# A change to a kernel

A Trainium2 kernel in raw Bass. Each change is traced through the code before it is run; then its result is given, and at the end why.

## The inputs

The reference program's inputs, by name, type and shape:

~~~text
L0_attn_x: float32 [2, 2048, 256]
L0_attn_w_attn: float32 [256, 768]
L0_attn_w_proj: float32 [256, 256]
L0_attn_lambda_q1: float32 [8]
L0_attn_lambda_q2: float32 [8]
L0_attn_lambda_k1: float32 [8]
L0_attn_lambda_k2: float32 [8]
L0_attn_gamma: float32 [16]
L0_ffn_gate_w: float32 [8, 256]
L0_ffn_beta: float32 [8]
L0_ffn_gate_proj_w: float32 [8, 256, 512]
L0_ffn_up_proj_w: float32 [8, 256, 512]
L0_ffn_down_proj_w: float32 [8, 512, 256]
L0_ffn_shared_gate_w: float32 [1, 256, 512]
L0_ffn_shared_up_w: float32 [1, 256, 512]
L0_ffn_shared_down_w: float32 [1, 512, 256]
L1_attn_in_proj_w: float32 [1024, 256]
L1_attn_conv_w: float32 [512, 1, 4]
L1_attn_conv_b: float32 [512]
L1_attn_x_proj_w: float32 [48, 512]
L1_attn_dt_proj_w: float32 [512, 16]
L1_attn_dt_proj_b: float32 [512]
L1_attn_A_log: float32 [512, 16]
L1_attn_D_skip: float32 [512]
L1_attn_out_proj_w: float32 [256, 512]
L1_ffn_k0: bool [512, 1024]
L1_ffn_k1: bool [1024, 1024]
L1_ffn_k2: bool [1024, 256]
L1_ffn_s0: float32 []
L1_ffn_s1: float32 []
L1_ffn_s2: float32 []
~~~

## The kernel

This version passes the check below. Parts that the changes do not touch are left out, as marked.

~~~python
import numpy as np
import concourse.bass as bass
from concourse import mybir
from contextlib import ExitStack
F32 = mybir.dt.float32
BF16 = mybir.dt.bfloat16
F16 = mybir.dt.float16
U32 = mybir.dt.uint32
U8 = mybir.dt.uint8
ACT = mybir.ActivationFunctionType
ALU = mybir.AluOpType
AX = mybir.AxisListType
P = 128
BATCH, T, D = 2, 2048, 256
N = BATCH * T
BLK = 512
NBLK = N // BLK
BPB = T // BLK
# ... lines 19 to 26 left out
CREDIT = 1
# ... lines 28 to 34 left out
CT = DI // P
NS = 16
NTAP = 4
# ... lines 38 to 49 left out
    def __init__(self, eng, sem, per_turn=0):
        self.eng, self.sem, self.per, self.n, self.base = eng, sem, per_turn, 0, 0
# ... lines 52 to 63 left out
def phase_norm_qkv(nc, io, keep, dram):
    with ExitStack() as ctx:
        sb = lambda name, shape, dt=F32: ctx.enter_context(nc.sbuf_tensor(name, shape, dt))
        ps = lambda name, shape, dt=F32: ctx.enter_context(nc.psum_tensor(name, shape, dt))
        sems = []
        sem = lambda name: credited(ctx, nc, sems, name)
# ... lines 70 to 79 left out
        before = sb("before", [P, P])
# ... lines 81 to 136 left out
        consts = sem("a_consts")
# ... lines 138 to 155 left out
        def _(sp):
# ... lines 157 to 163 left out
            def stores(b, q):
                blk = b * BPB + q
# ... lines 166 to 172 left out
            with sp.Fori(0, BATCH) as b:
                with sp.Fori(0, BPB) as q:
                    blk = b * BPB + q
# ... lines 176 to 191 left out
        def _(pool):
# ... lines 193 to 205 left out
            pool.affine_select(out=before[:], in_=before[:], compare_op=ALU.is_gt, fill=0.0, base=0,
                               pattern=[[1, P]], channel_multiplier=-1).then_inc(consts, 1)
# ... lines 208 to 217 left out
        def _(dve):
# ... lines 219 to 223 left out
            with dve.Fori(0, NBLK) as blk:
# ... lines 225 to 233 left out
                dve.tensor_scalar(rstd[:], mv[:, :, 1], EPS, None, ALU.add).then_inc(stats_ready, 1)
# ... lines 235 to 246 left out
                c.after(dve.tensor_tensor(sel[:], psL[:], beta[:].unsqueeze(1).to_broadcast([P, TPB, E]), ALU.add))
# ... lines 248 to 263 left out
                c.after(dve.tensor_tensor(both[:], hot[:, 0], hot[:, 1], ALU.add))
                for j in range(TPB):
                    ins = dve.tensor_tensor(seen[:, j + 1], seen[:, j], both[:, j], ALU.add)
# ... lines 267 to 280 left out
                c.after(dve.tensor_tensor(place[:], psK[:], region[:].unsqueeze(1).to_broadcast([P, TPB, E]), ALU.add))
# ... lines 282 to 287 left out
                c.after(dve.tensor_reduce(picked[:].rearrange("p w k j -> p (w k j)"),
                                          pick[:].rearrange("p w k j e -> p (w k j) e"), AX.X, ALU.add))
# ... lines 290 to 303 left out
            c.mark(dve.tensor_tensor(tail_f[:], count[:], region[:], ALU.add))
# ... lines 305 to 308 left out
            c.after(dve.tensor_reduce(tiles[:], wide[:, :, 0:NT], AX.X, ALU.add))
# ... lines 310 to 313 left out
            c.after(dve.tensor_reduce(ends[:], wide2[:, :, 0:E], AX.X, ALU.add))
            c.after(dve.tensor_tensor(starts[:], ends[:], tiles[:], ALU.subtract))
            c.after(dve.scalar_tensor_tensor(out=shift[:], in0=starts[:], scalar=-float(P), in1=region[:],
                                             op0=ALU.mult, op1=ALU.add))
# ... lines 318 to 323 left out
            c.after(dve.tensor_reduce(table_f[:, 0, NT:TT], wide2[:].rearrange("p e t -> p t e"), AX.X, ALU.add))
            c.after(dve.scalar_tensor_tensor(out=wide2[:], in0=routed, scalar=float(P),
                                             in1=shift[:].unsqueeze(2).to_broadcast([P, E, RT]),
                                             op0=ALU.mult, op1=ALU.add))
            c.after(dve.tensor_tensor(wide2[:], wide[:], wide2[:], ALU.mult))
            c.mark(dve.tensor_reduce(table_f[:, 1, NT:TT], wide2[:].rearrange("p e t -> p t e"), AX.X, ALU.add))
            c.mark(dve.memset(table_f[:, 0, 0:NT], float(E)))
            c.mark(dve.tensor_scalar(table_f[:, 1, 0:NT], iota_m, float(E * REG), None, ALU.add))
# ... lines 332 to 336 left out
            c.after(dve.tensor_reduce(yshift[:], pickall, AX.X, ALU.add))
            c.after(dve.tensor_tensor(yslot_f[:], keep["slot"][:].rearrange("p b k -> p (b k)"), yshift[:],
                                      ALU.subtract))
            c.after(dve.tensor_scalar(keep["yslot"][:].rearrange("p b k -> p (b k)"), yslot_f[:], float(N), None,
                                      ALU.add))
        @block.scalar
        def _(act):
# ... lines 344 to 351 left out
            act.copy(gateT[:].rearrange("p k e -> p (k e)"), psL[:, 0:KD, :].rearrange("p k e -> p (k e)"))\
               .then_inc(gateT_ready, 1)
            with act.Fori(0, BATCH) as b:
                with act.Fori(0, BPB) as q:
                    blk = b * BPB + q
# ... lines 357 to 361 left out
                    for k in range(KD):
                        ins = act.copy(xnT[:, k], psT[:, k])
# ... lines 364 to 374 left out
                    act.copy(keep["v"][:, b, :, bass.ds(q * TPB, TPB), :].rearrange("p h j d -> p j h d"),
                             psV[:].rearrange("p j (h d) -> p j h d", h=HEADS)).then_inc(v_free, 1)
        @block.tensor
        def _(pe):
            pe.wait_ge(w_in, 48 + CREDIT)
            pe.wait_ge(consts, 1 + CREDIT)
# ... lines 381 to 423 left out
def phase_experts(nc, io, keep, dram):
    with ExitStack() as ctx:
        sb = lambda name, shape, dt=F32: ctx.enter_context(nc.sbuf_tensor(name, shape, dt))
        ps = lambda name, shape, dt=F32: ctx.enter_context(nc.psum_tensor(name, shape, dt))
        sems = []
        sem = lambda name: credited(ctx, nc, sems, name)
# ... lines 430 to 444 left out
        gu_done, sg_ready, h_ready = sem("m_gu_done"), sem("m_sg_ready"), sem("m_h_ready")
# ... lines 446 to 486 left out
        def _(act):
            def step(i, s):
                if known(i, 0):
                    act.wait_ge(gu_done, i + 1 + CREDIT)
                    if known(i, 2):
                        act.wait_ge(h_ready, i - 1 + CREDIT)
                    act.activation(sg[:, s], psG[:, s], ACT.Silu).then_inc(sg_ready, 1)
                if known(i - 1, 0):
# ... lines 495 to 497 left out
                    act.copy(hT[:, 1 - s].rearrange("p m t -> p (m t)"), psH[:, 1 - s].rearrange("p m t -> p (m t)"))\
# ... lines 499 to 501 left out
        def _(dve):
            def step(i, s):
# ... lines 504 to 508 left out
                if known(i, 0):
# ... lines 510 to 512 left out
                    dve.tensor_tensor(h[:, s], sg[:, s], psU[:, s], ALU.mult).then_inc(h_ready, 1)
# ... lines 514 to 520 left out
        def _(pe):
# ... lines 522 to 529 left out
            def step(i, s):
                if known(i, 0):
                    e = pe.value_load(at(keep["table"][0:1, 0], i), min_val=0, max_val=E)
                    pe.wait_ge(xT_ready, i + 1 + CREDIT)
                    if known(i, 2):
                        pe.wait_ge(h_ready, i - 1 + CREDIT)
# ... lines 536 to 551 left out
                if known(i - 1, 0):
                    pe.wait_ge(h_ready, i + CREDIT)
# ... lines 554 to 559 left out
def score_steps():
    out = []
    for c in range(BPB):
# ... lines 563 to 570 left out
def phase_attention(nc, io, keep, dram):
    with ExitStack() as ctx:
        sb = lambda name, shape, dt=F32: ctx.enter_context(nc.sbuf_tensor(name, shape, dt))
        ps = lambda name, shape, dt=F32: ctx.enter_context(nc.psum_tensor(name, shape, dt))
        sems = []
        sem = lambda name: credited(ctx, nc, sems, name)
        STEPS, ITEMS = score_steps(), max_items()
# ... lines 578 to 582 left out
        LAG = 4
# ... lines 584 to 588 left out
        LAST = [max(k for k, s in enumerate(STEPS) if s[0] == c) for c in range(BPB)]
# ... lines 590 to 597 left out
        pmax = sb("pmax", [P, 2, ST_T, BPB])
# ... lines 599 to 648 left out
        def place_items():
# ... lines 650 to 652 left out
            for x, cost in enumerate(costs):
                at = (done + cost / 2) / sum(costs) - AHEAD
                done += cost
                k, where = 0, (at if at >= 0 else at + 1) * sum(spans)
                while sum(spans[:k + 1]) < where:
# ... lines 658 to 663 left out
        START = [("max", 0, x) for x in range(NITEM)] + [("turn", 0, 0)]
        START += [("max", 1, x) for k in range(NSTEP) for x in EARLY[k]]
        def fills_at(g):
# ... lines 667 to 674 left out
            for m in (n - 1, n):
                for c in range(BPB):
# ... lines 677 to 679 left out
        FILLS = [fills_at(g) for g in range(END)]
        PLACE = {fill: at for at, fill in enumerate(START + [x for fills in FILLS for x in fills])}
        def freed(eng, fill):
            at = PLACE[fill]
# ... lines 684 to 687 left out
        def sums_at(g, lag):
            return [(m, c) for m in (g // NSTEP - 1, g // NSTEP) for c in range(BPB)
# ... lines 690 to 726 left out
        def _(pool):
# ... lines 728 to 779 left out
            for g in range(END):
# ... lines 781 to 787 left out
                for m, c in sums_at(g, POST):
                    if c == BPB - 1:
                        combine(m)
        @block.scalar
        def _(act):
# ... lines 793 to 800 left out
            def copy_sum(n, c):
                act.wait_ge(pv_done, NSTEP * n + LAST[c] + 1 + CREDIT)
                act.copy(ov[c % 2][:], psV[:]).then_inc(ov_ready, 1)
            def copy_fold(n, c):
                at = PLACE[("fold", n, c)]
# ... lines 806 to 808 left out
                act.copy(o[:, n % 2, TPB * c:TPB * c + TPB].rearrange("p i a d -> p (i a d)"),
                         psR[at % BANKS][:, 0:TPB * 2 * OC]).then_inc(ring_free[at % BANKS], 1)
            def copy_max(n):
                at = PLACE[("turn", n, 0)]
                act.wait_ge(ring_full, at + 1 + CREDIT)
                act.wait_ge(mpart_ready, n + CREDIT)
                act.copy(mT[:], psR[at % BANKS][0:2 * ST_T, 0:P]).then_inc(ring_free[at % BANKS], 1)
# ... lines 816 to 827 left out
        def _(dve):
# ... lines 829 to 832 left out
            lc.after(dve.tensor_reduce(lam_s[:], lam_w[:], AX.X, ALU.add))
            dve.wait_ge(lam_exp, 1 + CREDIT)
            lc.after(dve.tensor_tensor(lam[:, 0:1], lam_e[:, 0:1], lam_e[:, 1:2], ALU.subtract))
            dve.tensor_scalar(lam[:, 1:2], lam[:, 0:1], LAMBDA_INIT, None, ALU.add).then_inc(lam_ready, 1)
# ... lines 837 to 844 left out
            def take_max(n, x):
                a, i, ch, w = ITEMS[x]
                at = PLACE[("max", n, x)]
# ... lines 848 to 858 left out
            def weights(n):
                freed(dve, ("fold", n, BPB - 1))
# ... lines 861 to 871 left out
            for g in range(END):
                fills(FILLS[g])
                for n, c in sums_at(g, POST):
                    if c == BPB - 1:
                        weights(n)
        @block.tensor
        def _(pe):
            pe.wait_ge(masks, 7 + CREDIT)
            def take(fill):
                at = PLACE[fill]
# ... lines 882 to 899 left out
            def fold_sum(n, c):
                pe.wait_ge(ov_ready, BPB * n + c + 1 + CREDIT)
# ... lines 902 to 927 left out
            def value_products(g):
# ... lines 929 to 933 left out
                if st == 0:
                    pe.wait_ge(v_ready, n + 1 + CREDIT)
                    pe.wait_ge(ov_ready, BPB * n + c + CREDIT)
# ... lines 937 to 950 left out
def phase_project(nc, io, keep, dram):
    with ExitStack() as ctx:
        sb = lambda name, shape, dt=F32: ctx.enter_context(nc.sbuf_tensor(name, shape, dt))
        ps = lambda name, shape, dt=F32: ctx.enter_context(nc.psum_tensor(name, shape, dt))
        sems = []
        sem = lambda name: credited(ctx, nc, sems, name)
# ... lines 957 to 1028 left out
        def _(pool):
            pool.memset(pcarry[:], 0.0).then_inc(pool_set, 1)
            pool.wait_ge(pool_set, 1 + CREDIT)
            with pool.Fori(0, NBLK) as blk:
# ... lines 1033 to 1042 left out
                pool.tensor_tensor(xf[:], x[:], f[:], ALU.add).then_inc(xf_ready, 1)
        @block.scalar
        def _(act):
# ... lines 1046 to 1048 left out
            def copy_heads(n):
                act.wait_ge(yT_done, n + 1 + CREDIT)
                act.wait_ge(o_done, n + CREDIT)
                for k in range(KD):
                    ins = act.copy(yT[:, k], psT[:, k])
# ... lines 1054 to 1056 left out
            with act.Fori(0, NBLK) as blk:
# ... lines 1058 to 1063 left out
                for k in range(KD):
                    ins = act.copy(xnT[:, k], psN[:, k])
# ... lines 1066 to 1070 left out
        def _(dve):
# ... lines 1072 to 1080 left out
            def heads_of(n):
                m = n % NBLK
                b, q = m // BPB, m % BPB
# ... lines 1084 to 1086 left out
            def head_squares(n):
# ... lines 1088 to 1091 left out
                c.after(dve.tensor_reduce(ss[:], sq[:], AX.X, ALU.add))
                dve.tensor_scalar(var[:], ss[:], 1.0 / VD, EPS, ALU.mult, ALU.add).then_inc(var_ready, 1)
# ... lines 1094 to 1106 left out
            with dve.Fori(0, NBLK) as blk:
# ... lines 1108 to 1114 left out
                for k in range(2):
                    for j in range(TPB):
                        c.mark(dve.scalar_tensor_tensor(out=xf[:, j], in0=routed[:, k, j],
                                                        scalar=weight[:, k, j:j + 1], in1=xf[:, j],
                                                        op0=ALU.mult, op1=ALU.add))
# ... lines 1120 to 1123 left out
                dve.tensor_tensor(x1[:], psO[:], xf[:], ALU.add).then_inc(x1_ready, 1)
# ... lines 1125 to 1132 left out
                dve.tensor_scalar(vare[:], mv[:, :, 1], EPS, None, ALU.add).then_inc(vare_ready, 1)
# ... lines 1134 to 1168 left out
def phase_state_space(nc, io, keep, dram, out):
    with ExitStack() as ctx:
        sb = lambda name, shape, dt=F32: ctx.enter_context(nc.sbuf_tensor(name, shape, dt))
        ps = lambda name, shape, dt=F32: ctx.enter_context(nc.psum_tensor(name, shape, dt))
        sems = []
        sem = lambda name: credited(ctx, nc, sems, name)
# ... lines 1175 to 1177 left out
        UNITS = NS * CT
        LOADS = 25
        HALO = NTAP - 1
        PAIR = CT // 2
        SEG = NS * PAIR
        AR, HR, CR, LAG = 4, 3, 6, 2
# ... lines 1184 to 1187 left out
        conv_w = sb("conv_w", [P, CT, NTAP])
# ... lines 1189 to 1193 left out
        sgn = sb("sgn", [P, 3])
        mag = sb("mag", [P, 3])
        fac = sb("fac", [P, 4])
        w0 = sb("w0", [P, KD, F1], F16)
        w1 = sb("w1", [P, FT, F1], F16)
        w2 = sb("w2", [P, FT, D], F16)
        pick = sb("pick", [3 * 2 * NS, 2 * NS], BF16)
        xT = sb("xT_s", [P, KD, BLK])
        xh = sb("xh", [P, KD, BLK], F16)
        xl = sb("xl", [P, KD, BLK], F16)
        x1 = sb("x1_s", [P, TPB, D])
        xc = sb("xc", [P, CT, HALO + BLK])
        cv = sb("cv", [P, CT, BLK])
        sz = sb("sz", [P, 2, CT, BLK])
        xs = sb("xs", [P, 2, CT, BLK])
        xdt = sb("xdt", [RANK, BLK])
        bc = sb("bc", [3 * 2 * NS, 2, BLK], BF16)
        bc_rest = sb("bc_rest", [2 * NS, BLK])
        bc_mid = sb("bc_mid", [2 * NS, BLK], BF16)
        dt_ = sb("dt", [P, 2, CT, BLK])
        dtx = sb("dtx", [P, 2, CT, BLK])
        crep = sb("crep", [P, 2, BLK])
        a = sb("a", [P, AR, BLK])
        h = sb("h_d", [P, HR, BLK])
        hc = sb("hc", [P, CR, BLK])
        state = sb("state", [P, CT, NS])
        f1h = sb("f1h", [P, FT, BLK], F16)
        f1l = sb("f1l", [P, FT, BLK], F16)
# ... lines 1222 to 1227 stand in the diff
        w_dt = cv[:, 1, 0:CT * RANK].rearrange("p (c r) -> p c r", c=CT)
        k0 = f1l[:].rearrange("p k t -> p (k t)").bitcast(U8)[:, 0:2 * KD * F1].rearrange("p (k f) -> p k f", f=F1)
        k2 = f2l[:].rearrange("p k t -> p (k t)").bitcast(U8)[:, 0:FT * D].rearrange("p (k f) -> p k f", f=D)
        kd = f1h[:].rearrange("p (k f) t -> p k (f t)", k=4)[:, 0:KD]
        k1 = f2h[:].rearrange("p k t -> p (k t)").bitcast(U8).rearrange("p (k f) -> p k f", k=FT)
        psY = [ps(f"psYd{i}", [P, BLK]) for i in range(PAIR)]
        psU = [ps(f"psU{i}", [P, BLK]) for i in range(2)]
        psX = [ps(f"psX{i}", [P, BLK]) for i in range(2)]
        psW = [ps(f"psW{s}", [P, BLK]) for s in range(2)]
        weights = sem("d_weights")
        consts = sem("d_consts")
        wt_full = sem("d_wt_full")
        wt_free = sem("d_wt_free")
        a_exp_ready = sem("d_a_exp")
        wchain = sem("d_wchain")
        w_ready = sem("d_w_ready")
        x_in = sem("d_x_in")
        x1_in = sem("d_x1_in")
        xh_ready = sem("d_xh_ready")
        xl_ready = sem("d_xl_ready")
        full = [sem(f"d_full{s}") for s in range(2)]
# ... lines 1249 to 1254 stand in the diff
        bc_cut = sem("d_bc_cut")
        bc_ready = sem("d_bc_ready")
        xchain = sem("d_xchain")
        xs_ready = sem("d_xs_ready")
        ab_ready = sem("d_ab_ready")
        ex_ready = sem("d_ex_ready")
        ln_ready = sem("d_ln_ready")
        dt_ready = sem("d_dt_ready")
        dtx_ready = sem("d_dtx_ready")
        b_full = sem("d_b_full")
        c_full = sem("d_c_full")
        crep_ready = sem("d_crep_ready")
        u_ready = sem("d_u_ready")
        a_ready = sem("d_a_ready")
        h_ready = sem("d_h_ready")
        hc_ready = sem("d_hc_ready")
        y_added = sem("d_y_added")
        state_zero = sem("d_state_zero")
        high_ready = sem("d_high_ready")
        yg_ready = sem("d_yg_ready")
        ys_ready = sem("d_ys_ready")
        out_sent = sem("d_out_sent")
        block = ctx.enter_context(nc.Block())
        OPS = {"xz": KD, "xd": CT, "dt": 1, "l1": 2 * KD, "l2": 2 * FT, "l3": 4 * FT, "out": 2 * CT}
        INPUTS = [("xz", e) for e in range(ET)] + [("xd", 0)] + [("dt", c) for c in range(CT)]
        def pieces(blk):
            plan = [[] for _ in range(UNITS)]
            def put(kind, e, at, cuts):
                done = 0
                for n, count in enumerate(cuts):
                    plan[at + n].append((kind, e, done, done + count))
                    done += count
                assert done == OPS[kind]
            for f, at in enumerate((0, 2, 4, 6)):
                put("l1", f, at, [4])
            if blk:
                put("out", 0, 8, [2, 2, 2, 2])
            put("l1", 4, 9, [4])
            put("l1", 5, 12, [4])
            if blk:
                put("out", 1, 12, [2, 2, 2, 2])
            put("l1", 6, 14, [4])
            put("l1", 7, 17, [4])
            put("l2", 0, 18, [4, 4, 4, 4])
            for f in range(1, FT):
                put("l2", f, 18 + 4 * f, [6, 5, 5])
            put("l3", 0, 52, [6, 6, 5, 5, 5, 5])
            put("l3", 1, 58, [6, 6, 5, 5, 5, 5])
            if blk + 1 < NBLK:
# ... lines 1304 to 1312 stand in the diff
        PLAN = [pieces(blk) for blk in range(NBLK)]
        ITEMS = [(0, kind, e) for kind, e in INPUTS]
        for blk in range(NBLK):
            for t in range(UNITS):
                for kind, e, lo, hi in PLAN[blk][t]:
                    if lo == 0:
                        ahead = 1 if kind in ("xz", "xd", "dt") else -1 if kind == "out" else 0
                        ITEMS.append((blk + ahead, kind, e))
        ITEMS += [(NBLK - 1, "out", j) for j in range(2)]
        PLACE = {item: (n % 2, n // 2 + 1) for n, item in enumerate(ITEMS)}
        assert len(PLACE) == len(ITEMS)
        def weight_copies():
            got = []
            for k in range(KD):
                for half in range(2):
                    got.append((winT[:, k, half * BLK:(half + 1) * BLK], psW[len(got) % 2][:]))
            for c in range(CT):
                got.append((woutT[:, c, :], psW[len(got) % 2][:, 0:D]))
            for c in range(CT):
                got.append((wxT[:, c, :], psW[len(got) % 2][:, 0:XD]))
            got.append((wdtT[:], psW[len(got) % 2][0:RANK, :]))
            return got
        def unit(g):
# ... lines 1336 to 1341 stand in the diff
        def _(sp):
            for s in sems:
                sp.sem_inc(s, CREDIT)
            loads = [
                (w_in, io["in_proj"].rearrange("(e p) d -> p e d", p=P)),
                (w_out, io["out_proj"].rearrange("(k p) i -> p k i", p=P)),
                (w_x[0:2 * NS], io["x_proj"][RANK:XD]),
                (w_x[2 * NS:XD], io["x_proj"][0:RANK]),
                (w_dt, io["dt_proj"].rearrange("(c p) r -> p c r", p=P)),
                (conv_w[:], io["conv_w"].rearrange("(c p) o t -> p c (o t)", p=P)),
                (a_log[:], io["A_log"].rearrange("(c p) s -> p c s", p=P)),
                (k0, io["k0"].rearrange("(k p) f -> p k f", p=P)),
                (k1, io["k1"].rearrange("(k p) f -> p k f", p=P)),
                (k2, io["k2"].rearrange("(k p) f -> p k f", p=P)),
            ]
            for n, name in enumerate(("conv_b", "dt_b", "D_skip")):
                for c in range(CT):
                    loads.append((vec[:, n, c:c + 1], io[name][c * P:(c + 1) * P].unsqueeze(1)))
            for n, name in enumerate(("s0", "s1", "s2")):
                loads.append((scal[:, n:n + 1], io[name].partition_broadcast(P)))
            for dst, src in loads:
                sp.dma_start(dst, src).then_inc(weights, 16)
            assert len(loads) == LOADS
            out_blk = out.rearrange("(n j p) d -> n p j d", j=TPB, p=P)
            def load_x(nb):
                sp.dma_start(xT[:], dram["xn2T"][:, :, nb * BLK:(nb + 1) * BLK].rearrange("k p t -> p k t"))\
                  .then_inc(x_in, 16)
            def load_x1(nb):
                sp.dma_start(x1[:], dram["x1"][nb * BLK:(nb + 1) * BLK, :].rearrange("(j p) d -> p j d", p=P))\
                  .then_inc(x1_in, 16)
            def freed(nb, kind, e):
                s, n = PLACE[(nb, kind, e)]
                sp.wait_ge(free[s], n + CREDIT)
# ... lines 1375 to 1380 left out
            freed(0, "xz", ET - 1)
            sp.wait_ge(xl_ready, 2 + CREDIT)
            load_x(1)
            for blk in range(NBLK):
                if blk:
                    for j in range(2):
                        freed(blk - 1, "l3", j)
                    load_x1(blk)
                    send(blk - 1)
                if blk + 2 < NBLK:
                    sp.wait_ge(xl_ready, 2 * blk + 4 + CREDIT)
                    freed(blk + 1, "xz", ET - 1)
                    load_x(blk + 2)
            send(NBLK - 1)
            sp.wait_ge(out_sent, 16 * NBLK + CREDIT)
            sp.wait_ge(x_in, 16 * NBLK + CREDIT)
            sp.wait_ge(x1_in, 16 * NBLK + CREDIT)
        @block.gpsimd
        def _(pool):
            c = Chain(pool, consts)
            c.after(pool.memset(pick[:], 1.0))
            for part in range(3):
                rows = slice(part * 2 * NS, (part + 1) * 2 * NS)
                ins = pool.affine_select(out=pick[rows], in_=pick[rows], compare_op=ALU.is_equal, fill=0.0, base=0,
                                         pattern=[[-1, 2 * NS]], channel_multiplier=1)
                c.after(ins) if part < 2 else c.mark(ins)
            def step_size(nb, c):
                pool.wait_ge(ln_ready, nb + 1 + CREDIT)
                pool.tensor_tensor(dt_[:, nb % 2, c], dt_[:, nb % 2, c], cv[:, c], ALU.add).then_inc(dt_ready, 1)
            def gate(nb, c):
# ... lines 1411 to 1416 stand in the diff
                blk, t, c_, s = unit(g)
                pool.wait_ge(crep_ready, g // PAIR + 1 + CREDIT)
# ... lines 1419 to 1432 stand in the diff
        def _(act):
            act.wait_ge(weights, 16 * LOADS + CREDIT)
            act.activation(a_exp[:], a_log[:], ACT.Exp).then_inc(a_exp_ready, 1)
            def filled(nb, kind, e):
                s, n = PLACE[(nb, kind, e)]
                act.wait_ge(full[s], n + CREDIT)
                return s
            def copy_x(nb):
                act.wait_ge(x_in, 16 * nb + 16 + CREDIT)
                if nb:
                    filled(nb - 1, "l1", FT - 1)
                act.copy(xh[:], xT[:]).then_inc(xh_ready, 1)
            def copy_xz(nb, e):
                s = filled(nb, "xz", e)
                if e < CT:
                    if e == 0:
                        act.wait_ge(halo_ready, nb + 1 + CREDIT)
                    act.wait_ge(dt_ready, CT * nb + CREDIT)
                    act.activation(cv[:, e], psW[s][:], ACT.Copy, scale=conv_w[:, e, HALO:NTAP]).then_inc(tap_ready, 1)
# ... lines 1452 to 1461 stand in the diff
                for e in (ET - 2, ET - 1):
                    s, n = PLACE[(nb, "xz", e)]
                    act.wait_ge(free[s], n + CREDIT)
                act.activation(sz[:, nb % 2], sz[:, nb % 2], ACT.Silu).then_inc(sz_ready, 1)
            def copy_step_rows(nb):
                s = filled(nb, "xd", 0)
                act.wait_ge(bc_cut, nb + 1 + CREDIT)
                act.copy(xdt[:], psW[s][2 * NS:XD, :]).then_inc(free[s], 1)
            def split_step(nb, c):
                s = filled(nb, "dt", c)
                act.wait_ge(xs_ready, CT * nb + CT + CREDIT)
                act.activation(cv[:, c], psW[s][:], ACT.Abs, bias=vec[:, 1, c:c + 1]).then_inc(ab_ready, 1)
                act.activation(dt_[:, nb % 2, c], psW[s][:], ACT.Relu, bias=vec[:, 1, c:c + 1]).then_inc(free[s], 1)
            def log_exp(nb):
                act.wait_ge(ab_ready, CT * nb + CT + CREDIT)
                act.activation(cv[:], cv[:], ACT.Exp, scale=-1.0).then_inc(ex_ready, 1)
            def log_term(nb):
                act.wait_ge(ex_ready, nb + 1 + CREDIT)
                for c in (CT - 2, CT - 1):
                    s, n = PLACE[(nb, "dt", c)]
                    act.wait_ge(free[s], n + CREDIT)
                act.activation(cv[:], cv[:], ACT.Ln, bias=1.0).then_inc(ln_ready, 1)
            def high_part(nb, kind, f):
                s = filled(nb, kind, f)
                dst = f1h if kind == "l1" else f2h
                act.activation(dst[:, f], psW[s][:], ACT.Relu).then_inc(high_ready, 1)
            def decay(g):
                blk, t, c, s = unit(g)
                act.wait_ge(dt_ready, CT * blk + c + 1 + CREDIT)
# ... lines 1491 to 1496 stand in the diff
                    act.wait_ge(hc_ready, PAIR * (k - 1) + CREDIT)
                act.copy(crep[:, k % 2], psX[(k + 1) % 2][:]).then_inc(crep_ready, 1)
# ... lines 1499 to 1505 stand in the diff
                split_step(0, c)
            log_exp(0)
            log_term(0)
            act.wait_ge(wchain, 1 + 1 + CREDIT)
            decay(0)
            decay(1)
            spread_copy(0)
            for g in range(ALL):
# ... lines 1514 to 1519 stand in the diff
                    for kind, e, lo, hi in PLAN[blk][t - 1]:
                        if hi < OPS[kind]:
                            continue
                        if kind in ("l1", "l2"):
                            high_part(blk, kind, e)
                        if kind == "xz":
                            copy_xz(blk + 1, e)
# ... lines 1527 to 1541 stand in the diff
        @block.vector
        def _(dve):
            c = Chain(dve, wchain)
            dve.wait_ge(weights, 16 * LOADS + CREDIT)
            c.mark(dve.tensor_scalar(sgn[:], scal[:], 0.0, None, ALU.is_ge))
            dve.wait_ge(a_exp_ready, 1 + CREDIT)
            c.after(dve.tensor_scalar(a_neg[:], a_exp[:], -1.0, None, ALU.mult))
            c.after(dve.tensor_scalar(sgn[:], sgn[:], 2.0, -1.0, ALU.mult, ALU.add))
            c.after(dve.tensor_tensor(mag[:], sgn[:], scal[:], ALU.mult))
            c.mark(dve.tensor_scalar(fac[:, 0:1], mag[:, 0:1], mag[:, 1:2], 64.0, ALU.mult, ALU.mult))
            c.mark(dve.tensor_scalar(fac[:, 2:3], sgn[:, 1:2], 0.25, None, ALU.mult))
            c.after(dve.tensor_scalar(fac[:, 3:4], sgn[:, 1:2], -0.125, None, ALU.mult))
            c.mark(dve.tensor_tensor(fac[:, 1:2], fac[:, 0:1], scal[:, 2:3], ALU.mult))
            c.after(dve.tensor_tensor(kd, k0[:, 0:KD], k0[:, KD:2 * KD], ALU.subtract))
            c.mark(dve.tensor_scalar(w0[:], kd, sgn[:, 0:1], None, ALU.mult))
            c.mark(dve.tensor_scalar(w1[:], k1, fac[:, 2:3], fac[:, 3:4], ALU.mult, ALU.add))
            dve.tensor_scalar(w2[:], k2, 2.0, -1.0, ALU.mult, ALU.add).then_inc(w_ready, 1)
            for n, (dst, src) in enumerate(weight_copies()):
                dve.wait_ge(wt_full, n + 1 + CREDIT)
                dve.tensor_copy(dst, src).then_inc(wt_free, 1)
            def filled(nb, kind, e):
                s, n = PLACE[(nb, kind, e)]
                dve.wait_ge(full[s], n + CREDIT)
                return s
            def cut_x(nb, k):
                dve.wait_ge(xh_ready, nb + 1 + CREDIT)
                dve.tensor_tensor(xl[:, k], xT[:, k], xh[:, k], ALU.subtract).then_inc(xl_ready, 1)
            def convolve(nb, c, tap):
                n = CT * nb + c
                if tap == 0:
                    s, nx = PLACE[(nb, "xz", c)]
                    dve.wait_ge(tap_ready, n + 1 + CREDIT)
                    dve.wait_ge(free[s], nx + CREDIT)
                else:
                    dve.wait_ge(conv_tap, HALO * n + tap + CREDIT)
                dve.scalar_tensor_tensor(out=cv[:, c], in0=xc[:, c, tap:tap + BLK], scalar=conv_w[:, c, tap:tap + 1],
                                         in1=cv[:, c], op0=ALU.mult, op1=ALU.add).then_inc(conv_tap, 1)
            def carry_halo(nb):
                dve.wait_ge(conv_tap, HALO * CT * (nb + 1) + CREDIT)
                if (nb + 1) % BPB == 0:
                    dve.memset(xc[:, :, 0:HALO], 0.0).then_inc(halo_ready, 1)
                else:
                    dve.tensor_copy(xc[:, :, 0:HALO], xc[:, :, BLK:]).then_inc(halo_ready, 1)
            def cut_bc(nb, step):
                v, R = nb % 2, 2 * NS
                s = PLACE[(nb, "xd", 0)][0]
                if step == 0:
                    filled(nb, "xd", 0)
                    if nb >= 2:
                        dve.wait_ge(c_full, NS * 2 * (nb - 1) + CREDIT)
                        dve.wait_ge(b_full, NS * 2 * (nb - 1) + CREDIT)
                    dve.tensor_copy(bc[0:R, v], psW[s][0:R, :]).then_inc(xchain, 1)
                    dve.wait_ge(xchain, 3 * nb + 1 + CREDIT)
                    dve.tensor_tensor(bc_rest[:], psW[s][0:R, :], bc[0:R, v], ALU.subtract).then_inc(bc_cut, 1)
                if step == 1:
                    dve.wait_ge(bc_cut, nb + 1 + CREDIT)
                    dve.tensor_copy(bc_mid[:], bc_rest[:]).then_inc(xchain, 1)
                    dve.tensor_copy(bc[R:2 * R, v], bc_rest[:])
                if step == 2:
                    dve.wait_ge(xchain, 3 * nb + 2 + CREDIT)
                    dve.tensor_tensor(bc_rest[:], bc_rest[:], bc_mid[:], ALU.subtract).then_inc(xchain, 1)
                if step == 3:
                    dve.wait_ge(xchain, 3 * nb + 3 + CREDIT)
                    dve.tensor_copy(bc[2 * R:3 * R, v], bc_rest[:]).then_inc(bc_ready, 1)
            def scaled_input(nb, c):
                dve.wait_ge(dt_ready, CT * nb + c + 1 + CREDIT)
                dve.wait_ge(xs_ready, CT * nb + c + 1 + CREDIT)
                dve.tensor_tensor(dtx[:, nb % 2, c], dt_[:, nb % 2, c], xs[:, nb % 2, c], ALU.mult).then_inc(dtx_ready, 1)
            def input_term(g):
                blk, t, c, s = unit(g)
                if g % PAIR == 0:
                    dve.wait_ge(b_full, g // PAIR + 1 + CREDIT)
                dve.wait_ge(dtx_ready, CT * blk + c + 1 + CREDIT)
                if g >= 2:
                    dve.wait_ge(h_ready, g - 1 + CREDIT)
                dve.tensor_tensor(psU[g % 2][:], dtx[:, blk % 2, c], psX[g // PAIR % 2][:], ALU.mult).then_inc(u_ready, 1)
            def scan(g):
                blk, t, c, s = unit(g)
# ... lines 1620 to 1625 stand in the diff
                                       ALU.mult, ALU.add).then_inc(h_ready, 1)
            def add_skip(nb, c):
                dve.wait_ge(y_added, UNITS * nb + SEG * (c // PAIR + 1) + CREDIT)
                dve.scalar_tensor_tensor(out=xs[:, nb % 2, c], in0=xs[:, nb % 2, c], scalar=vec[:, 2, c:c + 1],
                                         in1=psY[c % PAIR][:], op0=ALU.mult, op1=ALU.add).then_inc(yg_ready, 1)
            def low_part(nb, kind, f):
                s = PLACE[(nb, kind, f)][0]
                dve.wait_ge(high_ready, 2 * FT * nb + (f if kind == "l1" else FT + f) + 1 + CREDIT)
                hi, lo = (f1h, f1l) if kind == "l1" else (f2h, f2l)
                dve.scalar_tensor_tensor(out=lo[:, f], in0=psW[s][:], scalar=0.0, in1=hi[:, f],
                                         op0=ALU.max, op1=ALU.subtract).then_inc(free[s], 1)
            def sign_out(nb, f):
                if f == 0:
                    dve.wait_ge(x1_in, 16 * nb + 16 + CREDIT)
                    dve.wait_ge(out_sent, 16 * nb + CREDIT)
                s = filled(nb, "l3", f)
                dve.scalar_tensor_tensor(out=r[:, 2 * f:2 * f + 2].rearrange("p j d -> p (j d)"),
                                         in0=psW[s][:], scalar=fac[:, 1:2],
                                         in1=x1[:, 2 * f:2 * f + 2].rearrange("p j d -> p (j d)"),
                                         op0=ALU.mult, op1=ALU.add).then_inc(free[s], 1)
            def add_out(nb, j):
                s = filled(nb, "out", j)
                sl, nl = PLACE[(nb, "l3", j)]
                dve.wait_ge(free[sl], nl + CREDIT)
                dve.tensor_tensor(r[:, 2 * j:2 * j + 2].rearrange("p j d -> p (j d)"), psW[s][:],
                                  r[:, 2 * j:2 * j + 2].rearrange("p j d -> p (j d)"), ALU.add).then_inc(free[s], 1)
            dve.memset(xc[:, :, 0:HALO], 0.0).then_inc(halo_ready, 1)
            dve.wait_ge(wt_free, len(weight_copies()) + CREDIT)
            for c in range(CT):
                for tap in range(HALO):
                    convolve(0, c, tap)
            carry_halo(0)
            for k in range(KD):
                cut_x(0, k)
            for step in range(4):
                cut_bc(0, step)
            for c in range(CT):
                scaled_input(0, c)
            input_term(0)
            for g in range(ALL):
                blk, t, c, s = unit(g)
                if g + 1 < ALL:
                    input_term(g + 1)
                scan(g)
                if t == 0 and blk:
                    sign_out(blk - 1, 1)
                if t == 1 and blk:
                    for i in range(PAIR):
                        add_skip(blk - 1, PAIR + i)
                if t == 33:
                    for i in range(PAIR):
                        add_skip(blk, i)
                if t:
                    for kind, e, lo, hi in PLAN[blk][t - 1]:
                        if hi < OPS[kind]:
                            continue
                        if kind in ("l1", "l2"):
                            low_part(blk, kind, e)
                        if kind == "l3":
                            sign_out(blk, e)
# ... lines 1686 to 1701 stand in the diff
            for j in range(2):
                add_out(NBLK - 1, j)
        @block.tensor
        def _(pe):
            pe.wait_ge(weights, 16 * LOADS + CREDIT)
            pe.wait_ge(consts, 4 + CREDIT)
            ident = keep["ident"]
            n = [0]
            def bank():
                if n[0] >= 2:
                    pe.wait_ge(wt_free, n[0] - 1 + CREDIT)
                n[0] += 1
                return psW[(n[0] - 1) % 2]
            for k in range(KD):
                for half in range(2):
                    dst = bank()
                    for e in range(4):
                        ins = pe.transpose(dst[:, e * P:(e + 1) * P], w_in[:, half * 4 + e, k * P:(k + 1) * P], ident[:])
                    ins.then_inc(wt_full, 1)
            for c in range(CT):
                dst = bank()
                for k in range(KD):
                    ins = pe.transpose(dst[:, k * P:(k + 1) * P], w_out[:, k, c * P:(c + 1) * P], ident[:])
                ins.then_inc(wt_full, 1)
            for c in range(CT):
                pe.transpose(bank()[:, 0:XD], w_x[:, c * P:(c + 1) * P], ident[0:XD, 0:XD]).then_inc(wt_full, 1)
            dst = bank()
            for c in range(CT):
# ... lines 1730 to 1733 left out
            def place(nb, kind, e, first):
                s, n = PLACE[(nb, kind, e)]
                if first and n > 1:
                    pe.wait_ge(free[s], n - 1 + CREDIT)
                return s, psW[s]
            def freed(nb, kind, e):
                s, n = PLACE[(nb, kind, e)]
                pe.wait_ge(free[s], n + CREDIT)
            def input_products(nb, kind, e, lo, hi):
                s, dst = place(nb, kind, e, lo == 0)
                v = nb % 2
                if kind == "xz":
# ... lines 1746 to 1749 left out
                elif kind == "xd":
                    for c in range(lo, hi):
                        pe.wait_ge(xs_ready, CT * nb + c + 1 + CREDIT)
                        ins = pe.matmul(dst[0:XD, :], wxT[:, c], xs[:, v, c], start=(c == 0), stop=(c == CT - 1))
                else:
                    if e == 0:
                        freed(nb, "xd", 0)
# ... lines 1757 to 1803 left out
            def spread_c(k):
                if k:
                    pe.wait_ge(u_ready, PAIR * k + CREDIT)
                pe.matmul(psX[(k + 1) % 2][:], pick[:, NS + k % NS:NS + k % NS + 1].to_broadcast([3 * 2 * NS, P]),
                          bc[:, k // (NS * 2) % 2], start=True, stop=True).then_inc(c_full, 1)
            def add_state(g):
                blk, t, c, s = unit(g)
                if s == 0 and g >= SEG:
                    pe.wait_ge(yg_ready, g // SEG * PAIR - PAIR + c % PAIR + 1 + CREDIT)
                pe.wait_ge(hc_ready, g + 1 + CREDIT)
                pe.matmul(psY[c % PAIR][:], ident[:], hc[:, g % CR], start=(s == 0), stop=(s == NS - 1),
# ... lines 1815 to 1819 left out
            for g in range(ALL):
                blk, t, c, s = unit(g)
                k = g // PAIR + 1
                if g % PAIR == 0 and k < SPREADS:
                    spread_b(k)
                for kind, e, lo, hi in PLAN[blk][t]:
                    if kind in ("xz", "xd", "dt"):
# ... lines 1827 to 1831 left out
                if g % PAIR == 0 and k < SPREADS:
# ... lines 1833 to 1850 left out
        sb = lambda c, name, shape, dt=F32: c.enter_context(nc.sbuf_tensor(name, shape, dt))
# ... lines 1852 to 1872 left out
_SHORT = {
# ... lines 1874 to 1877 left out
    "L0_ffn_shared_down_w": "shared_down", "L1_attn_in_proj_w": "in_proj", "L1_attn_conv_w": "conv_w",
# ... lines 1879 to 1900 left out
~~~

## The check

Each version is built for the chip and then run in the instruction-level simulator with its race detector on. The run must end, and the outputs must be finite and agree with the reference within bounds. A version can fail by a data race, a semaphore race, a deadlock, NaN or inf, wrong values, a read of memory that it has not written, or a refusal by the build. The simulator fills memory that was never written with NaN and refuses most reads of bytes that still belong to an earlier tile.

## Change 1, to the kernel above

~~~diff
--- before.py
+++ after.py
@@ -1222,6 +1222,7 @@
         f2h = sb("f2h", [P, FT, BLK], F16)
         f2l = sb("f2l", [P, FT, BLK], F16)
         r = sb("r", [P, TPB, D])
+        shifted = sb("shifted", [P, BLK])
         w_in = dtx[:, 0].rearrange("p c (h t) -> p (c h) t", h=2)
         w_out = dt_[:, 0, 0:KD]
         w_x = cv[0:XD, 0]
@@ -1249,6 +1250,8 @@
         free = [sem(f"d_free{s}") for s in range(2)]
         tap_ready = sem("d_tap_ready")
         conv_tap = sem("d_conv_tap")
+        shift_ready = sem("d_shift_ready")
+        state_ready = sem("d_state_ready")
         halo_ready = sem("d_halo_ready")
         sz_copied = sem("d_sz_copied")
         sz_ready = sem("d_sz_ready")
@@ -1304,9 +1307,9 @@
                 for e in range(CT):
                     put("xz", e, 1 + 2 * e, [2])
                 put("xz", CT, 25, [2])
-                put("xd", 0, 28, [2, 2])
+                put("xd", 0, 30, [2, 2])
                 for c in range(CT):
-                    put("dt", c, 33 + 4 * c, [1])
+                    put("dt", c, 35 + 4 * c, [1])
                 for e in range(CT + 1, ET):
                     put("xz", e, 48 + e - CT, [2])
             return plan
@@ -1336,6 +1339,9 @@
             blk, t = g // UNITS, g % UNITS
             pair, step = t // SEG, t % SEG
             return blk, t, pair * PAIR + step % PAIR, step // PAIR
+        def kept(g):
+            blk, t = g // UNITS, g % UNITS
+            return UNITS * sum(b % BPB < BPB - 1 for b in range(blk)) + t + 1
         ALL = NBLK * UNITS
         SPREADS = ALL // PAIR
         @block.sync
@@ -1411,6 +1417,24 @@
                 pool.wait_ge(yg_ready, CT * nb + c + 1 + CREDIT)
                 pool.wait_ge(sz_ready, nb + 1 + CREDIT)
                 pool.tensor_tensor(sz[:, nb % 2, c], xs[:, nb % 2, c], sz[:, nb % 2, c], ALU.mult).then_inc(ys_ready, 1)
+            def convolve(nb, c, tap):
+                n = CT * nb + c
+                if tap == 0:
+                    s, nx = PLACE[(nb, "xz", c)]
+                    pool.wait_ge(tap_ready, n + 1 + CREDIT)
+                    pool.wait_ge(free[s], nx + CREDIT)
+                pool.wait_ge(conv_tap, HALO * n + tap + CREDIT)
+                pool.tensor_scalar(shifted[:], xc[:, c, tap:tap + BLK], conv_w[:, c, tap:tap + 1], None, ALU.mult)\
+                    .then_inc(shift_ready, 1)
+                pool.wait_ge(shift_ready, HALO * (n - CT) + tap + 1 + CREDIT)
+                pool.tensor_tensor(cv[:, c], shifted[:], cv[:, c], ALU.add).then_inc(conv_tap, 1)
+            def scaled_input(nb, c):
+                pool.wait_ge(dt_ready, CT * nb + c + 1 + CREDIT)
+                pool.wait_ge(xs_ready, CT * nb + c + 1 + CREDIT)
+                if nb >= 2:
+                    pool.wait_ge(u_ready, UNITS * (nb - 1) + CREDIT)
+                pool.tensor_tensor(dtx[:, nb % 2, c], dt_[:, nb % 2, c], xs[:, nb % 2, c], ALU.mult).then_inc(dtx_ready, 1)
+            pool.wait_ge(consts, 4 + CREDIT)
             for c_ in range(CT):
                 step_size(0, c_)
             for g in range(ALL):
@@ -1419,14 +1443,18 @@
                 pool.wait_ge(h_ready, g + 1 + CREDIT)
                 if g >= CR:
                     pool.wait_ge(y_added, g - CR + 1 + CREDIT)
-                pool.tensor_tensor(hc[:, g % CR], h[:, g % HR], crep[:, g // PAIR % 2], ALU.mult)
-                pool.tensor_copy(state[:, c_, s:s + 1], h[:, g % HR, BLK - 1:BLK]).then_inc(hc_ready, 1)
+                pool.tensor_tensor(hc[:, g % CR], h[:, g % HR], crep[:, g // PAIR % 2], ALU.mult).then_inc(hc_ready, 1)
                 if blk and t in (3, 5):
                     gate(blk - 1, PAIR + (t - 3) // 2)
                 if t in (35, 37):
                     gate(blk, (t - 35) // 2)
-                if blk + 1 < NBLK and t in (50, 53, 56, 59):
-                    step_size(blk + 1, (t - 50) // 3)
+                if blk + 1 < NBLK:
+                    if 3 <= t < 3 + 2 * HALO * CT and t % 2:
+                        convolve(blk + 1, (t - 3) // 2 // HALO, (t - 3) // 2 % HALO)
+                    if t in (53, 55, 57, 59):
+                        step_size(blk + 1, (t - 53) // 2)
+                    if t in (54, 56, 58, 60):
+                        scaled_input(blk + 1, (t - 54) // 2)
             for i in range(PAIR):
                 gate(NBLK - 1, PAIR + i)
         @block.scalar
@@ -1452,10 +1480,10 @@
                     act.copy(xc[:, e, HALO:], psW[s][:]).then_inc(free[s], 1)
                 else:
                     act.copy(sz[:, nb % 2, e - CT], psW[s][:]).then_inc(free[s], 1)
-            def silu_conv(nb):
+            def silu_conv(nb, channels):
                 if nb >= 2:
                     act.wait_ge(ys_ready, CT * (nb - 1) + CREDIT)
-                for c in range(CT):
+                for c in channels:
                     act.wait_ge(conv_tap, HALO * (CT * nb + c + 1) + CREDIT)
                     act.activation(xs[:, nb % 2, c], cv[:, c], ACT.Silu, bias=vec[:, 0, c:c + 1]).then_inc(xs_ready, 1)
             def silu_gate(nb):
@@ -1491,6 +1519,11 @@
                 if g >= AR:
                     act.wait_ge(h_ready, g - AR + 1 + CREDIT)
                 act.activation(a[:, g % AR], dt_[:, blk % 2, c], ACT.Exp, scale=a_neg[:, c, s:s + 1]).then_inc(a_ready, 1)
+            def keep_state(g):
+                blk, t, c, s = unit(g)
+                if blk % BPB < BPB - 1:
+                    act.wait_ge(h_ready, g + 1 + CREDIT)
+                    act.copy(state[:, c, s:s + 1], h[:, g % HR, BLK - 1:BLK]).then_inc(state_ready, 1)
             def spread_copy(k):
                 act.wait_ge(c_full, k + 1 + CREDIT)
                 if k >= 2:
@@ -1499,7 +1532,7 @@
             for e in range(ET):
                 copy_xz(0, e)
             copy_x(0)
-            silu_conv(0)
+            silu_conv(0, range(CT))
             silu_gate(0)
             copy_step_rows(0)
             for c in range(CT):
@@ -1514,6 +1547,8 @@
                 blk, t, c, s = unit(g)
                 if g + 2 < ALL:
                     decay(g + 2)
+                if g:
+                    keep_state(g - 1)
                 if g % PAIR == PAIR - 1 and g // PAIR + 1 < SPREADS:
                     spread_copy(g // PAIR + 1)
                 if t:
@@ -1527,15 +1562,15 @@
                         if kind == "dt":
                             split_step(blk + 1, e)
                 if blk + 1 < NBLK:
-                    if t == 16:
-                        silu_conv(blk + 1)
+                    if t == 28:
+                        silu_conv(blk + 1, range(CT))
                     if t == 19:
                         copy_x(blk + 1)
-                    if t == 31:
+                    if t == 33:
                         copy_step_rows(blk + 1)
-                    if t == 47:
+                    if t == 49:
                         log_exp(blk + 1)
-                    if t == 48:
+                    if t == 50:
                         log_term(blk + 1)
                     if t == 54:
                         silu_gate(blk + 1)
@@ -1620,6 +1655,8 @@
                 dve.wait_ge(a_ready, g + 1 + CREDIT)
                 if g >= HR:
                     dve.wait_ge(hc_ready, g - HR + 1 + CREDIT)
+                    if unit(g - HR)[0] % BPB < BPB - 1:
+                        dve.wait_ge(state_ready, kept(g - HR) + CREDIT)
                 dve.wait_ge(u_ready, g + 1 + CREDIT)
                 dve.tensor_tensor_scan(h[:, g % HR], a[:, g % AR], psU[g % 2][:],
                                        0.0 if blk % BPB == 0 else state[:, c, s:s + 1],
@@ -1686,16 +1723,12 @@
                         if kind == "out":
                             add_out(blk - 1, e)
                 if blk + 1 < NBLK:
-                    if 3 <= t < 3 + HALO * CT:
-                        convolve(blk + 1, (t - 3) // HALO, (t - 3) % HALO)
-                    if t == 15:
+                    if t == 28:
                         carry_halo(blk + 1)
                     if t in (20, 21):
                         cut_x(blk + 1, t - 20)
-                    if 30 <= t < 34:
-                        cut_bc(blk + 1, t - 30)
-                    if t in (52, 55, 58, 61):
-                        scaled_input(blk + 1, (t - 52) // 3)
+                    if 32 <= t < 36:
+                        cut_bc(blk + 1, t - 32)
             sign_out(NBLK - 1, 1)
             for i in range(PAIR):
                 add_skip(NBLK - 1, PAIR + i)
~~~

### Trace

1. The diff in order.
 - New SBUF `shifted` [P, BLK] fp32, 2048 bytes per partition.
 - New semaphores `shift_ready`, `state_ready`.
 - Plan: `xd` moves 28 to 30, `dt` moves 33+4c to 35+4c.
 - New helper `kept(g)`.
 - Pool gains `convolve`, `scaled_input` and a wait on `consts`. The `state` copy leaves Pool, and `hc_ready` moves onto the product. `step_size` moves to t=53,55,57,59.
 - Act gains `keep_state`. `silu_conv` moves to 28, `copy_step_rows` to 33, `log_exp` to 49, `log_term` to 50.
 - DVE `scan` gains a wait on `state_ready`. The in-loop `convolve` and `scaled_input` leave DVE. `carry_halo` moves to 28, `cut_bc` to 32..35.

2. Constants. "out" has 2*CT = 8 operations, so CT=4 and PAIR=2. UNITS=64, NBLK=8, BPB=4. `l2` has cuts summing to 16 = 2*FT, so FT=8.

3. Does `kept` match the increments? `keep_state(g-1)` runs for g=1..511 and increments only when blk%4<3. Unit 0 gives 1 and `kept(0)`=0+0+1=1. Unit 191 (blk 2, t 63) gives 128+64=192. Block 3 adds none. Unit 256 (blk 4) gives 192+1=193, and the sum over blocks 0..3 is 3, so 193. The last kept unit is in block 6. The counts agree.

4. Can scan(g) overwrite `h[:, g % HR]` under a reader? Pool reads it, closed by `hc_ready` g-3+1. Act reads it, closed by `state_ready, kept(g - HR)`. At g=192 the guard tests block 2 and waits for 190 (unit 189). At g=195 the earlier unit is in block 3, which Act does not read. Closed.

5. Does scan read `state` before it is written? scan(64) reads the column written by keep_state(0), and scan(3) already waited for it. The last columns of a block are waited for by the first three scans of the next, long before they are read. The overwrite by keep_state waits `h_ready, g + 1`, after the scan that read it. Block 4 starts from 0.0 and block 5 reads what block 4 kept. Closed.

6. Is there a cycle through Act? At iteration g Act issues decay(g+2), then waits for scan(g-1). That scan needs a(g-1), issued at g-3, and state g-4, kept at g-3. Pool's hc(g-4) needs only `crep` already copied. No cycle at g=1, 28 or 511.

7. Pool `convolve`. For nb=1, c=0, tap 0: n=4, `conv_tap` waits 12, the count of DVE's block 0. Then `shift_ready` waits 3*0+0+1=1. The last is nb=7, c=3, tap 2: n=31, 3*27+3=84 = 7*12. The `shifted` product is waited for before the add, and the add before the next overwrite. The Trainium skill (GPSIMD Engine Reference) warns that consecutive Pool instructions are no barrier between cores; these dependencies carry semaphore waits anyway. Triggers are odd t from 3 to 25, giving 12 taps, c=0..3.

8. Who writes its inputs? `cv[:, c]` comes from Act with `tap_ready, n + 1`; `xc[:, c, HALO:]` from Act with `free[s]`; the halo from DVE, before Act's `halo_ready` wait and so before those increments. `conv_w` comes by DMA, which Act awaited before any `tap_ready`. Closed. DVE and Pool both increment `conv_tap`, but Pool starts only after 12, so no wait can be met by the wrong one.

9. `carry_halo(nb)` at 28 waits `conv_tap` 12*(nb+1); Pool finished its last tap at 25. The next writer of `xc`, copy_xz(nb+1, 0), waits `halo_ready` nb+2, which is exactly the initial memset plus carries 0..nb. Closed.

10. `scaled_input` on Pool writes `dtx[:, nb%2, c]`. Readers are input terms of block nb-2 on DVE, closed by `u_ready, UNITS*(nb-1)`. For nb=1 slot 1 is fresh, since `w_in` aliases slot 0 only. Does add_skip on DVE overwrite `xs` under Pool's read? DVE waited `dtx_ready` for that channel in `input_term`. Does Act's Relu overwrite `dt_` under it? Act has waited for scans that follow that `dtx_ready`. Both close. The block 0 increments by DVE precede the `h_ready` that Pool awaited.

11. Timing of the tail: `dt` on PE at 35,39,43,47, split_step at 36..48, log_exp 49, log_term 50, step sizes from 53, scaled inputs from 54. decay at t=62 needs c=0 (t=53), at 63 c=1 (55). input_term at t=63 needs c=0 (54). No backward dependency.

12. Banks of psW. At t=30 the order is l2 f=3, then xd. xd needs l2 f=2 freed (PE ended at 28, DVE frees at 29). PE waits for `xs_ready` from Act at 28, which needs Pool at 25; none needs PE 30. l2 f=4 at 34 needs f=3 freed at 33. dt 0 at 35 needs xd, freed by Act at 33 after DVE's `bc_cut` at 32. xz 5 at 49 needs l2 f=7 freed at iteration 49, before the next units are needed. PLACE follows the same plan. Closed.

13. `xs` for blk+1 at t=28 waits `ys_ready` CT*blk; gates finish at Pool t=5. `cv` is reused only after `dt_ready` CT*nb. Closed.

14. Operands: `tensor_scalar` and `tensor_tensor` on Pool touch SBUF only. `pool.wait_ge(consts, 4)` matches four increments, as PE expects. The mixed multiply and add in fp32 changes at most rounding.

15. Space. Weights w0,w1,w2: 24,576; pick 64; xT,xh,xl,x1: 12,288; xc 8,240; cv 8,192; sz,xs,dt,dtx: 65,536; xdt,bc,bc_rest,bc_mid: 7,168; crep,a,h,hc: 30,720; state 256; f1h..f2l 32,768; r 4,096. That is 193,904. Transposed weights, as their uses suggest: 8,192+4,096+768+2,048, giving 209,008. Small ones are about 940 and ident 512: 210,460. With `shifted` it is 212,508. The Trainium skill (SBUF) leaves about 208 KiB, 212,992. The remainder is a few hundred bytes. Declarations left out (`keep`, 1187-1193) could consume it; the printed lines do not show that.

16. Forecast: no race or cycle follows from the printed lines. The riskiest new access is Act's read of `h[:, g % HR]` against the next scan, closed by `dve.wait_ge(state_ready, kept(g - HR) + CREDIT)`. The remaining doubt is the narrow space total. A pass is expected.

Verdict before the run: it passes the check (chance of passing: 77 in 100).

### Result

The version passed the check. It also gave the right result on a Trainium2 chip.

## Why change 1 passed

A near version deadlocked:

~~~text
DeadlockException: Deadlock detected!
simulate(): machine quiescent with 43 timeline(s) still parked — deadlock:
  core 0 I-30257: parked on SemWait { wait: SyncWait { sync_type: semaphore, id: 210, ant_name: Some("d_xl_ready"), wait_mode: sem_ge_imm, wait_value: Some(5), wait_reg: None }, receive_overhead_ns: 0 }
  core 0 I-30357: parked on SemWait { wait: SyncWait { sync_type: semaphore, id: 217, ant_name: Some("d_shift_ready"), wait_mode: sem_ge_imm, wait_value: Some(14), wait_reg: None }, receive_overhead_ns: 35 }
[cut]
~~~

From that version to this one:

~~~diff
--- before.py
+++ after.py
@@ -1427,5 +1427,5 @@
                 pool.tensor_scalar(shifted[:], xc[:, c, tap:tap + BLK], conv_w[:, c, tap:tap + 1], None, ALU.mult)\
                     .then_inc(shift_ready, 1)
-                pool.wait_ge(shift_ready, HALO * n + tap + 1 + CREDIT)
+                pool.wait_ge(shift_ready, HALO * (n - CT) + tap + 1 + CREDIT)
                 pool.tensor_tensor(cv[:, c], shifted[:], cv[:, c], ALU.add).then_inc(conv_tap, 1)
             def scaled_input(nb, c):
~~~

The easiest break was the move of `convolve` to Pool with a new semaphore. Block 0's convolution stays on DVE, whose version increments only `conv_tap`, so `shift_ready` starts at CREDIT when Pool begins with block 1. Pool's first call has n = 4, tap = 0. After its product the semaphore holds 2, and `pool.wait_ge(shift_ready, HALO * (n - CT) + tap + 1 + CREDIT)` asks for 2. The last call, n = 31 and tap = 2, asks for 84 + CREDIT, which is 7 blocks of 12 taps.

The near version left out `- CT` and asked for 12 + 0 + 1 + 1 = 14. That is the printed `d_shift_ready` value. Only later instructions of the same Pool queue could raise it, so Pool parks at t = 3 of block 0. By the code, `hc_ready` then has four increments and DVE's scan of unit 7 wants a fifth. `cut_x` at t = 20 is never reached, so sync parks on `xl_ready` at 2*0 + 4 + 1 = 5, also as printed. The DVE link is likely, since its line is cut from the message. The deciding rule comes from the code: a cumulative wait must count only increments made under that name. `conv_tap` rightly keeps `HALO * n`, because DVE did raise it twelve times.

The trace in hindsight. The deciding step is 7: it puts the first `shift_ready` wait at 1 and the last at 84 before CREDIT, and both recount. Step 6 is false where it says hc(g-4) "needs only `crep` already copied": it also waits for `h_ready` and, once its unit reaches CR, for `y_added`, and it stands behind earlier Pool work such as `convolve`. That queue link is how the near version stopped. The result settles the doubt of step 15: the build found room for `shifted`, though the exact remainder stays unshown because that step took some sizes from left-out declarations.

To carry over. When part of a loop moves to another engine with a new semaphore while its first block stays behind, check that each cumulative wait on the new name leaves out the block that never increments it, and that waits on the shared name still include it.
